# A change to a kernel

A Trainium2 kernel in Tile for eight cores. Each change is traced through the code before it is run; then its result is given, and at the end why.

## The inputs

From the reference program:

~~~python
kernel_name = 'mk_adaln_ffn_d1_seqx_r4_720240'
~~~

The reference program's inputs, by name, type and shape, before any split over the cores:

~~~text
x: bfloat16 [8, 256, 512]
cond_2048: bfloat16 [8, 512]
L0_cond_Wq: bfloat16 [256, 256]
L0_cond_Wk: bfloat16 [256, 256]
L0_cond_Wv: bfloat16 [256, 256]
L0_cond_b: bfloat16 [1]
L0_ffn_w1: bfloat16 [2048, 512]
L0_ffn_b1: bfloat16 [2048]
L0_ffn_ln_g: bfloat16 [2048]
L0_ffn_ln_b: bfloat16 [2048]
L0_ffn_w2: bfloat16 [512, 2048]
L0_ffn_b2: bfloat16 [512]
~~~

## The kernel

This version passes the check below.

~~~python
import contextlib
from concourse import bass, mybir
from concourse.kernels.custom_comms.mesh import tile_mesh_allgather_device
AF = mybir.ActivationFunctionType
ALU = mybir.AluOpType
AX = mybir.AxisListType
BF = mybir.dt.bfloat16
F32 = mybir.dt.float32
F16 = mybir.dt.float16
I16 = mybir.dt.int16
ENG = mybir.EngineType
NCORE = 8
RG = [list(range(NCORE))]
C = 256
T = 512
INNER = 2048
EPS = 1e-5
QFLOOR = 1e-5 * (1e-5 ** 0.5)
F16_MAGIC = 1536.0
NG = 4
R, J = 64, 2
W, D = INNER // J, T // J
FILL = 384
def input_shard_spec():
    s = ("core_a", "core_b", "hbm")
    return {
        "x": (s, None, None),
        "cond_2048": (s, None),
        "L0_ffn_w1": (s, None),
        "L0_ffn_w2": (None, s),
    }
def kernel(tc, ins, outs):
    nc = tc.nc
    V, S, G, PE = nc.vector, nc.scalar, nc.gpsimd, nc.tensor
    out = outs[0]
    x, mask = ins["x"], ins["cond_2048"]
    def after(inst, earlier, why):
        tc.add_manual_dep(
            inst.ins, earlier.ins.name,
            mybir.DependencyInfo(mybir.DependencyClass.Sync, mybir.DependencyReason.DATA), reason=why)
    with contextlib.ExitStack() as st:
        cp = st.enter_context(tc.sbuf_pool(name="const", bufs=1))
        wp = st.enter_context(tc.sbuf_pool(name="work", bufs=2))
        ps_s = st.enter_context(tc.psum_pool(name="ps_s", bufs=2))
        ps_av = st.enter_context(tc.psum_pool(name="ps_av", bufs=1))
        ps_m = st.enter_context(tc.psum_pool(name="ps_m", bufs=3))
        st.enter_context(tc.manual_schedule(engines={ENG.PE, ENG.Activation, ENG.DVE, ENG.Pool}))
        cache = {}
        def tile(name, shape, dt):
            if name not in cache:
                cache[name] = cp.tile(shape, dt, name=name)
            return cache[name]
        def misc(shape, dt, name):
            return ps_m.tile(shape, dt, name=name, tag="misc")
        wq = {n: tile("w_" + n, [128, 2, C], BF) for n in ("Wq", "Wk", "Wv")}
        xs = tile("xs", [128, 2, T], BF)
        w1s = tile("w1s", [128, 2, T], BF)
        w2s = tile("w2s", [128, 4, 256], BF)
        mrow = tile("mrow", [4, 128], BF)
        def load_w(e, n, ob):
            e.dma_start(out=wq[n][:, ob], in_=ins["L0_cond_" + n][ob * 128:(ob + 1) * 128, :])
        load_w(nc.sync, "Wq", 0)
        load_w(nc.scalar, "Wk", 0)
        for a in range(2):
            (nc.sync, nc.scalar)[a].dma_start(out=xs[:, a], in_=x[0, a * 128:(a + 1) * 128, :])
        nc.sync.dma_start(out=wq["Wv"][:], in_=ins["L0_cond_Wv"].rearrange("(a p) c -> p a c", p=128))
        nc.sync.dma_start(out=mrow[:], in_=mask.rearrange("o (a p) -> (o a) p", p=128))
        nc.sync.dma_start(out=w1s[:], in_=ins["L0_ffn_w1"].rearrange("(a p) t -> p a t", p=128))
        nc.sync.dma_start(out=w2s[:], in_=ins["L0_ffn_w2"].rearrange("(a p) t -> p a t", p=128))
        load_w(nc.sync, "Wq", 1)
        load_w(nc.sync, "Wk", 1)
        ident = tile("ident", [128, 128], BF)
        identf = tile("identf", [128, 128], F32)
        ident16 = tile("ident16", [128, 128], F16)
        ones = tile("ones", [128, 128], F32)
        warm = tile("warm", [128, T], BF)
        nhalf = tile("nhalf", [128, 1], F32)
        nmagic = tile("nmagic", [128, 1], F32)
        bsum = tile("bsum", [128, 128], F32)
        wTq = tile("wTq", [128, 2, 16, 32], BF)
        wTk = tile("wTk", [128, 2, 16, 32], BF)
        wTv = tile("wTv", [128, 2, C], BF)
        vaug = tile("vaug", [128, 4, 16, 32], BF)
        V.memset(warm[:], 0.0)
        G.memset(ones[:], 1.0)
        G.affine_select(identf[:], ones[:], pattern=[[-1, 128]], compare_op=ALU.is_equal,
                        fill=0.0, base=0, channel_multiplier=1)
        V.memset(wTq[:].rearrange("p a b c -> p (a b c)"), 0.0)
        V.tensor_copy(ident[:], identf[:])
        V.memset(wTk[:].rearrange("p a b c -> p (a b c)"), 0.0)
        G.memset(vaug[:].rearrange("p a b c -> p (a b c)"), 0.0)
        G.memset(nhalf[:], -0.5)
        G.memset(nmagic[:], -F16_MAGIC)
        G.tensor_copy(ident16[:], identf[:])
        bv = bsum[:].rearrange("p (j r) -> p j r", j=J)
        G.tensor_tensor(bv, identf[:, 0:R].unsqueeze(1).to_broadcast([128, J, R]),
                        identf[:, R:2 * R].unsqueeze(1).to_broadcast([128, J, R]), ALU.add)
        wps = ps_s.tile([128, 2, T], F32, name="sc", tag="sc")
        for i in range(9):
            PE.matmul(wps[:, 0], warm[:, :128], warm[:], start=True, stop=True)
        def w_transposed(n, ob, dst, pad, evac):
            p = misc([128, 2, 128], BF, "wT_ps")
            for cb in range(2):
                PE.transpose(p[:, cb], wq[n][:, ob, cb * 128:(cb + 1) * 128], ident[:])
            if pad:
                evac(dst[:, :, ob * 8:(ob + 1) * 8, 0:16], p[:].rearrange("p a (h d) -> p a h d", d=16))
            else:
                evac(dst[:, :, ob * 128:(ob + 1) * 128], p[:])
        QT = tile("QT", [128, 4, T], BF)
        KT = tile("KT", [128, 4, T], BF)
        def proj(sg, w, dst):
            p = misc([128, T], F32, "pj_ps")
            for kc in range(2):
                PE.matmul(p[:], w[:, kc, sg * 4:(sg + 1) * 4, :], xs[:, kc], start=kc == 0, stop=kc == 1)
            return lambda evac: evac(dst[:, sg], p[:])
        mcol = tile("mcol", [128, 4], F32)
        def mask_column():
            p = misc([128, 4], BF, "mcol_ps")
            PE.transpose(p[:], mrow[:], ident[:4, :4])
            V.tensor_copy(mcol[:], p[:])
            V.tensor_copy(vaug[:, :, :, 16:17], mcol[:].unsqueeze(2).unsqueeze(3).to_broadcast([128, 4, 16, 1]))
        def vproj(tt):
            p = misc([128, C], F32, "v_ps")
            for kc in range(2):
                PE.matmul(p[:], xs[:, kc, tt * 128:(tt + 1) * 128], wTv[:, kc], start=kc == 0, stop=kc == 1)
            V.tensor_scalar(vaug[:, tt, :, 0:16], p[:].rearrange("p (h d) -> p h d", d=16),
                            mcol[:, tt:tt + 1], None, ALU.mult)
        asum = tile("asum", [128, 2], F32)
        W1T = tile("W1T", [128, 8, 4, 256], BF)
        W2T = tile("W2T", [128, 8, 2, T], BF)
        wmean = tile("wmean", [128, 2], F32)
        wm127 = tile("wm127", [128, 2], F32)
        asums = tile("asums", [128, 8, 2], F32)
        thr = tile("thr", [128, 2], F32)
        nthr = tile("nthr", [128, 2], F32)
        gate = []
        def weight_sum(i, w):
            V.tensor_reduce(asum[:, i:i + 1], w[:].rearrange("p a b -> p (a b)"), AX.X, ALU.add,
                            apply_absolute_value=True)
        def weight_means():
            p = misc([128, 8, 2], F32, "as_ps")
            PE.matmul(p[:], ones[:], asums[:], start=True, stop=True)
            V.tensor_reduce(wmean[:], p[:].rearrange("p r f -> p f r"), AX.X, ALU.add)
            V.tensor_scalar(wmean[:], wmean[:], 1.0 / (INNER * T), 1e-5, ALU.mult, ALU.max)
            V.tensor_scalar(thr[:], wmean[:], 0.5, None, ALU.mult)
            V.tensor_scalar(nthr[:], wmean[:], -0.5, None, ALU.mult)
            V.tensor_scalar(wm127[:], wmean[:], 1.0 / 127.0, None, ALU.mult)
        def ternary(i, w):
            pos = wp.tile([128, 1024], BF, name="pos")
            neg = wp.tile([128, 1024], BF, name="neg")
            tern = tile(f"tern{i}", [128, 1024], BF)
            wf = w[:].rearrange("p a b -> p (a b)")
            V.tensor_scalar(pos[:], wf, thr[:, i:i + 1], None, ALU.is_gt)
            V.tensor_scalar(neg[:], wf, nthr[:, i:i + 1], None, ALU.is_lt)
            V.tensor_tensor(tern[:], pos[:], neg[:], ALU.subtract)
        def ternary_T(i, nb):
            p = misc([128, 1024], BF, "tern_ps")
            tv = cache[f"tern{i}"][:].rearrange("p (a b) -> p a b", a=nb)
            nk = 1024 // nb // 128
            pv = p[:].rearrange("p (k b) -> p k b", k=nk)
            for a in range(nb):
                for k in range(nk):
                    PE.transpose(pv[:, k, a * 128:(a + 1) * 128], tv[:, a, k * 128:(k + 1) * 128], ident[:])
            gate[:] = [V.tensor_copy(tile(f"mine{i}", [128, 1024], BF)[:], p[:])]
        def weights_exchange():
            with tc.collective(replica_groups=RG, shared_outs=[W1T[:], W2T[:]], sems=2) as cc:
                for i, dst in enumerate((W1T, W2T)):
                    cc.remote_dma_broadcast_einops(dst[:].rearrange("p r k c -> p r (k c)"), cache[f"mine{i}"][:],
                                                   remote_sem=cc.sems[i], repeat="R p f -> S p R f")
                for i, dst in enumerate((W1T, W2T)):
                    cc.wait_inc(cc.sems[i], 16, acquire=[dst[:]])
        def late(out_ap, in_ap):
            after(nc.sync.dma_start(out=out_ap, in_=in_ap), gate[0], "weights first")
        b1 = tile("b1", [128, INNER], BF)
        lng = tile("lng", [128, W], BF)
        lnb = tile("lnb", [128, W], BF)
        xr = tile("xr", [128, NG, D], BF)
        br = tile("br", [128, D], BF)
        xb = tile("xb", [128, NG, D], F32)
        def late_loads():
            late(b1[:], ins["L0_ffn_b1"][:].unsqueeze(0).to_broadcast([128, INNER]))
            for t, n in ((lng, "L0_ffn_ln_g"), (lnb, "L0_ffn_ln_b")):
                for j in range(J):
                    late(t[j * R:(j + 1) * R, :], ins[n][j * W:(j + 1) * W].unsqueeze(0).to_broadcast([R, W]))
            for j in range(J):
                sl, dl = slice(j * R, (j + 1) * R), slice(j * D, (j + 1) * D)
                late(xr[sl], x[0].rearrange("(g r) t -> r g t", r=R)[:, :, dl])
                late(br[sl], ins["L0_ffn_b2"][dl].unsqueeze(0).to_broadcast([R, D]))
        def residual():
            G.tensor_tensor(xb[:], xr[:], br[:].unsqueeze(1).to_broadcast([128, NG, D]), ALU.add)
        steps = [(sg, kt, hp) for sg in range(4) for kt in range(4) for hp in range(2)]
        scs, avs, pts = {}, {}, {}
        def scores(n, fill=False):
            if n >= len(steps):
                return
            sg, kt, hp = steps[n]
            scs[n] = ps_s.tile([128, 2, T], F32, name="sc", tag="sc")
            if fill:
                PE.matmul(scs[n][:, 0, 0:FILL], ident[:], xs[:, 0, 0:FILL], start=True, stop=True)
            for hh in range(2):
                j = hp * 2 + hh
                PE.matmul(scs[n][:, hh], KT[32 * j:32 * j + 32, sg, kt * 128:(kt + 1) * 128],
                          QT[32 * j:32 * j + 32, sg, :], start=True, stop=True)
        def exp(n):
            pts[n] = wp.tile([128, 2, T], BF, name="pt", bufs=4)
            S.activation(pts[n][:], scs.pop(n)[:], AF.Exp, scale=0.25)
        def values(n):
            sg, kt, hp = steps[n]
            if (kt, hp) == (0, 0):
                avs[sg] = ps_av.tile([128, 4, 4, 32], F32, name="av", tag="av")
            pt = pts.pop(n)
            for hh in range(2):
                h = hp * 2 + hh
                for qt in range(4):
                    PE.matmul(avs[sg][:, qt, h, :], pt[:, hh, qt * 128:(qt + 1) * 128], vaug[:, kt, sg * 4 + h, :],
                              start=(kt == 0 and h == 0 and qt == 0), stop=kt == 3, skip_group_check=True)
        def col(g, name):
            return tile(f"{name}{g}", [128, 1], F32)[:]
        def normalize(g):
            p = avs[g]
            yT = tile(f"yT{g}", [128, 4, R], BF)
            rec = wp.tile([128, 4, 4, 1], F32, name="rec")
            V.reciprocal(rec[:], p[:, :, :, 16:17])
            V.tensor_tensor(yT[:].rearrange("p q (h d) -> p q h d", d=16), p[:, :, :, 0:16],
                            rec[:].to_broadcast([128, 4, 4, 16]), ALU.mult)
        def quant(qs, amax):
            V.tensor_scalar(qs, amax, QFLOOR, 1.0 / 127.0, ALU.max, ALU.mult)
            V.reciprocal(qs, qs)
        def rows(g):
            yc = misc([128, T], BF, "yc_ps")
            for qt in range(4):
                for j in range(J):
                    PE.transpose(yc[j * R:(j + 1) * R, qt * 128:(qt + 1) * 128], cache[f"yT{g}"][:, qt], ident[:])
            V.tensor_reduce(col(g, "am"), yc[:], AX.X, ALU.max, apply_absolute_value=True)
            quant(col(g, "qs"), col(g, "am"))
            S.activation(tile(f"ja{g}", [128, T], BF)[:], yc[:], AF.Square, accum_out=col(g, "ssq"))
        def quantize(g):
            qb = misc([128, R], F32, "qb_ps")
            PE.matmul(qb[:], col(g, "qs")[:R].to_broadcast([R, 128]), identf[:R, :R], start=True, stop=True)
            yi = wp.tile([128, 4, R], I16, name="yi")
            V.tensor_tensor(yi[:], cache[f"yT{g}"][:], qb[:].unsqueeze(1).to_broadcast([128, 4, R]), ALU.mult)
            V.tensor_copy(tile(f"xq{g}", [128, 4, R], BF)[:], yi[:])
        def rsqrt(dst, msq, n):
            G.tensor_scalar(dst, msq, 1.0 / n, EPS, ALU.mult, ALU.add)
            G.tensor_tensor(dst, dst, nhalf[:], ALU.pow)
        def dequant(dq, amax, k):
            V.tensor_scalar(dq, dq, amax, 1e-5, ALU.mult, ALU.max)
            V.tensor_scalar(dq, dq, wm127[:, k:k + 1], None, ALU.mult)
        def scale1_pool(g):
            rsqrt(col(g, "dq"), col(g, "ssq"), T)
        def scale1(g):
            dequant(col(g, "dq"), col(g, "am"), 0)
            V.reciprocal(col(g, "rdq"), col(g, "dq"))
            V.tensor_scalar(tile(f"dg{g}", [128, R], BF)[:], ident[:, :R], col(g, "rdq"), None, ALU.mult)
            V.tensor_scalar(col(g, "hd"), col(g, "dq"), 0.5, None, ALU.mult)
        f1ps = {}
        def ffn1(g, c, ks, wide=False):
            if ks[0] == 0:
                if wide:
                    if c == 0:
                        f1ps[g, "w"] = ps_s.tile([128, 2, T], F32, name="sc", tag="sc")
                    f1ps[g, c] = f1ps[g, "w"][:, c]
                else:
                    f1ps[g, c] = misc([128, 512], F32, "f1_ps")[:]
            p = f1ps[g, c]
            for k in ks:
                for j in range(J):
                    c0 = j * W + c * 512
                    if k < 4:
                        lhsT, rhs = cache[f"xq{g}"][:, k], W1T[:, c0 // 256:c0 // 256 + 2, k, :]
                    else:
                        lhsT, rhs = cache[f"dg{g}"][:], b1[:, c0:c0 + 512]
                    PE.matmul(p[j * R:(j + 1) * R], lhsT, rhs, start=k == 0, stop=k == 4)
        def tanh(g, c):
            p = f1ps[g, c]
            th = wp.tile([128, 512], BF, name="th", bufs=3)
            S.activation(th[:], p, AF.Tanh, scale=col(g, "hd"))
            V.scalar_tensor_tensor(tile(f"u{g}", [128, W], BF)[:, c * 512:(c + 1) * 512], th[:], 1.0, p,
                                   ALU.add, ALU.mult)
        def gelu(g):
            S.activation(tile(f"g{g}", [128, W], BF)[:], cache[f"u{g}"][:], AF.Gelu, scale=col(g, "hd"),
                         accum_out=tile(f"sm{g}", [128, 2], F32)[:, 0:1])
        def gelu_sq(g):
            S.activation(tile(f"jb{g}", [128, W], BF)[:], cache[f"g{g}"][:], AF.Square,
                         accum_out=cache[f"sm{g}"][:, 1:2])
        def ln_stats(g):
            p = misc([128, 2], F32, "xs_ps")
            PE.matmul(p[:], bsum[:], cache[f"sm{g}"][:], start=True, stop=True)
            nmu, e2, var = col(g, "nmu"), col(g, "e2"), col(g, "var")
            V.tensor_scalar(nmu, p[:, 0:1], -1.0 / INNER, None, ALU.mult)
            V.tensor_scalar(e2, p[:, 1:2], 1.0 / INNER, EPS, ALU.mult, ALU.add)
            V.scalar_tensor_tensor(var, nmu, nmu, e2, ALU.mult, ALU.subtract, reverse1=True)
            G.tensor_tensor(var, var, nhalf[:], ALU.pow)
        def ln_norm(g):
            V.tensor_scalar(tile(f"hn{g}", [128, W], BF)[:], cache[f"g{g}"][:], col(g, "nmu"), col(g, "var"),
                            ALU.add, ALU.mult)
        def ln_gain(g, E):
            E.tensor_tensor(cache[f"hn{g}"][:], cache[f"hn{g}"][:], lng[:], ALU.mult)
        def ln_bias(g, E):
            E.tensor_tensor(cache[f"hn{g}"][:], cache[f"hn{g}"][:], lnb[:], ALU.add)
        def absmax(g):
            V.tensor_reduce(col(g, "a2"), cache[f"hn{g}"][:], AX.X, ALU.max, apply_absolute_value=True)
        def absmax_rows(g):
            t = misc([1, 128], F32, "am_ps")
            PE.transpose(t[:], col(g, "a2"), identf[:])
            mr = wp.tile([1, R], F32, name="mr")
            V.tensor_reduce(mr[:], t[:].rearrange("o (j r) -> o r j", j=J), AX.X, ALU.max)
            p = misc([128, 1], F32, "am2_ps")
            for j in range(J):
                PE.matmul(p[j * R:(j + 1) * R], mr[:], ones[0:1, 0:1], start=True, stop=True)
            V.tensor_copy(col(g, "a2"), p[:])
            quant(col(g, "q2"), col(g, "a2"))
        def hn_sq(g):
            S.activation(cache[f"jb{g}"][:], cache[f"hn{g}"][:], AF.Square, accum_out=col(g, "s2"))
        def scale2_pool(g):
            p = misc([128, 1], F32, "xs_ps")
            PE.matmul(p[:], bsum[:], col(g, "s2"), start=True, stop=True)
            V.tensor_copy(col(g, "s2"), p[:])
            rsqrt(col(g, "d2"), col(g, "s2"), INNER)
        def scale2(g):
            dequant(col(g, "d2"), col(g, "a2"), 1)
        NB = W // 128
        def hq(g):
            V.tensor_scalar(tile(f"hq{g}", [128, W], F16)[:], cache[f"hn{g}"][:], col(g, "q2"), F16_MAGIC,
                            ALU.mult, ALU.add)
        def hT(g, split, wide=False):
            if wide:
                p = ps_s.tile([128, NB, 128], F16, name="hT_ps", tag="sc")
            else:
                p = misc([128, NB, 128], F16, "hT_ps")
            for b in range(NB):
                PE.transpose(p[:, b], cache[f"hq{g}"][:, b * 128:(b + 1) * 128], ident16[:])
            t = tile(f"hT{g}", [128, NB, 128], BF)
            n = NB - split
            V.tensor_scalar(t[:, :n], p[:, :n], -F16_MAGIC, None, ALU.add)
            if split:
                S.activation(t[:, n:], p[:, n:], AF.Identity, bias=nmagic[:])
        f2ps = {}
        def ffn2(g, wide=False):
            p = ps_s.tile([128, D], F32, name="f2_ps", tag="sc") if wide else misc([128, D], F32, "f2_ps")
            f2ps[g] = p
            n = 0
            for b in range(NB):
                for j in range(J):
                    it = j * NB + b
                    for jj in range(J):
                        PE.matmul(p[jj * R:(jj + 1) * R], cache[f"hT{g}"][:, b, j * R:(j + 1) * R],
                                  W2T[:, it // 2, it % 2, jj * D:(jj + 1) * D],
                                  start=n == 0, stop=n == NB * J - 1)
                    n += 1
        def output(g):
            V.scalar_tensor_tensor(tile(f"o{g}", [128, D], BF)[:], f2ps[g][:], col(g, "d2"), xb[:, g],
                                   ALU.mult, ALU.add)
        oall = [tile(f"oall{g}", [128, 8, D], BF) for g in range(NG)]
        def send(cc, g):
            cc.remote_dma_broadcast_einops(oall[g][:], cache[f"o{g}"][:], remote_sem=cc.sems[g],
                                           repeat="R p f -> S p R f")
            cc.wait_inc(cc.sems[g], 16, acquire=[oall[g][:]])
            for j in range(J):
                (nc.sync, nc.scalar)[j].dma_start(
                    out=out[:, g * R:(g + 1) * R, j * D:(j + 1) * D].rearrange("b r d -> r b d"),
                    in_=oall[g][j * R:(j + 1) * R])
        w_transposed("Wq", 0, wTq, True, V.tensor_copy)
        w_transposed("Wk", 0, wTk, True, S.copy)
        weight_sum(0, w1s)
        eq = proj(0, wTq, QT)
        ek = proj(0, wTk, KT)
        eq(S.copy)
        ek(V.tensor_copy)
        for ob in range(2):
            w_transposed("Wv", ob, wTv, False, V.tensor_copy)
        scores(0)
        scores(1)
        mask_column()
        vproj(0)
        weight_sum(1, w2s)
        tile_mesh_allgather_device(tc, asums[:], asum[:], "R p f -> S p R f", replica_groups=RG)
        vproj(1)
        def project(sg, w, dst):
            proj(sg, w, dst)(V.tensor_copy)
        plan = {
            0: [lambda: vproj(2)],
            1: [lambda: vproj(3), lambda: project(1, wTq, QT)],
            2: [lambda: project(1, wTk, KT)],
            3: [weight_means, lambda: ternary(0, w1s)],
            4: [lambda: ternary(1, w2s)],
            5: [lambda: ternary_T(0, 2)],
            6: [lambda: ternary_T(1, 4), weights_exchange, late_loads],
            7: [lambda: w_transposed("Wq", 1, wTq, True, V.tensor_copy),
                lambda: w_transposed("Wk", 1, wTk, True, V.tensor_copy)],
            8: [lambda: normalize(0), lambda: project(2, wTq, QT)],
            9: [lambda: rows(0), lambda: project(2, wTk, KT)],
            10: [lambda: scale1_pool(0), lambda: quantize(0), lambda: scale1(0)],
            11: [lambda: project(3, wTq, QT)],
            12: [lambda: project(3, wTk, KT)],
            13: [],
            14: [lambda: ffn1(0, 0, (0, 1, 2, 3))],
            15: [lambda: ffn1(0, 0, (4,))],
            16: [lambda: tanh(0, 0), lambda: normalize(1), lambda: ffn1(0, 1, (0, 1, 2))],
            17: [lambda: rows(1), lambda: ffn1(0, 1, (3, 4))],
            18: [lambda: tanh(0, 1), lambda: scale1_pool(1), lambda: quantize(1), lambda: scale1(1)],
            19: [lambda: ffn1(1, 0, (0, 1, 2))],
            20: [lambda: ffn1(1, 0, (3, 4))],
            21: [lambda: tanh(1, 0), lambda: ffn1(1, 1, (0, 1, 2))],
            22: [lambda: ffn1(1, 1, (3, 4))],
            23: [lambda: tanh(1, 1)],
            24: [lambda: normalize(2), lambda: gelu(0), lambda: gelu(1), lambda: gelu_sq(0), lambda: gelu_sq(1)],
            25: [lambda: rows(2), lambda: ln_stats(0), lambda: ln_norm(0), lambda: ln_gain(0, G),
                 lambda: quantize(2)],
            26: [lambda: ln_stats(1), lambda: ln_norm(1), lambda: ln_gain(1, V), lambda: ln_bias(1, V),
                 lambda: scale1_pool(2), lambda: scale1(2), lambda: ln_bias(0, G), lambda: ffn1(2, 0, (0, 1, 2))],
            27: [lambda: absmax(1), lambda: ffn1(2, 0, (3, 4))],
            28: [lambda: tanh(2, 0), lambda: absmax_rows(1), lambda: hq(1), lambda: ffn1(2, 1, (0, 1, 2))],
            29: [residual, lambda: ffn1(2, 1, (3, 4)), lambda: absmax(0)],
            30: [lambda: tanh(2, 1), lambda: hT(1, 0), lambda: absmax_rows(0), lambda: hq(0)],
            31: [],
        }
        for n in range(32):
            exp(n)
            scores(n + 2, fill=8 <= n < 12)
            values(n)
            for piece in plan[n]:
                piece()
        normalize(3)
        gelu(2)
        rows(3)
        gelu_sq(2)
        ffn2(1)
        quantize(3)
        hT(0, 0)
        scale1_pool(3)
        hn_sq(1)
        scale1(3)
        ffn1(3, 0, (0, 1, 2, 3, 4), wide=True)
        ffn1(3, 1, (0, 1, 2, 3, 4), wide=True)
        ln_stats(2)
        ln_norm(2)
        ln_gain(2, V)
        tanh(3, 0)
        ffn2(0)
        tanh(3, 1)
        gelu(3)
        hn_sq(0)
        gelu_sq(3)
        ln_bias(2, V)
        scale2_pool(1)
        scale2(1)
        absmax(2)
        scale2_pool(0)
        absmax_rows(2)
        ln_stats(3)
        scale2(0)
        ln_norm(3)
        with tc.collective(replica_groups=RG, shared_outs=[o[:] for o in oall], sems=NG) as cc:
            output(1)
            send(cc, 1)
            output(0)
            send(cc, 0)
            ln_gain(3, V)
            hn_sq(2)
            ln_bias(3, V)
            hq(2)
            hT(2, 4)
            scale2_pool(2)
            absmax(3)
            ffn2(2)
            hn_sq(3)
            absmax_rows(3)
            hq(3)
            hT(3, 4, wide=True)
            scale2(2)
            output(2)
            scale2_pool(3)
            scale2(3)
            send(cc, 2)
            ffn2(3, wide=True)
            output(3)
            send(cc, 3)
~~~

## The check

Each version is built for the chip and then run in the instruction-level simulator with its race detector on. The run must end, and the outputs must be finite and agree with the reference within bounds. A version can fail by a data race, a semaphore race, a deadlock, NaN or inf, wrong values, a read of memory that it has not written, or a refusal by the build. The simulator fills memory that was never written with NaN and refuses most reads of bytes that still belong to an earlier tile. Tile gives a tile its slot at its first write; tiles of one tag take their slots in the order in which the code first writes them, while other ready work may be reordered; a deadlock over slots is found when the kernel is built.

## Change 1, to the kernel above

~~~diff
--- before.py
+++ after.py
@@ -96,8 +96,9 @@
         G.tensor_tensor(bv, identf[:, 0:R].unsqueeze(1).to_broadcast([128, J, R]),
                         identf[:, R:2 * R].unsqueeze(1).to_broadcast([128, J, R]), ALU.add)
         wps = ps_s.tile([128, 2, T], F32, name="sc", tag="sc")
-        for i in range(9):
-            PE.matmul(wps[:, 0], warm[:, :128], warm[:], start=True, stop=True)
+        def warm_up(n):
+            for i in range(n):
+                PE.matmul(wps[:, 0], warm[:, :128], warm[:], start=True, stop=True)
         def w_transposed(n, ob, dst, pad, evac):
             p = misc([128, 2, 128], BF, "wT_ps")
             for cb in range(2):
@@ -226,6 +227,7 @@
         def quant(qs, amax):
             V.tensor_scalar(qs, amax, QFLOOR, 1.0 / 127.0, ALU.max, ALU.mult)
             V.reciprocal(qs, qs)
+        ycs = {}
         def rows(g):
             yc = misc([128, T], BF, "yc_ps")
             for qt in range(4):
@@ -233,7 +235,9 @@
                     PE.transpose(yc[j * R:(j + 1) * R, qt * 128:(qt + 1) * 128], cache[f"yT{g}"][:, qt], ident[:])
             V.tensor_reduce(col(g, "am"), yc[:], AX.X, ALU.max, apply_absolute_value=True)
             quant(col(g, "qs"), col(g, "am"))
-            S.activation(tile(f"ja{g}", [128, T], BF)[:], yc[:], AF.Square, accum_out=col(g, "ssq"))
+            ycs[g] = yc
+        def rows_sq(g):
+            S.activation(tile(f"ja{g}", [128, T], BF)[:], ycs[g][:], AF.Square, accum_out=col(g, "ssq"))
         def quantize(g):
             qb = misc([128, R], F32, "qb_ps")
             PE.matmul(qb[:], col(g, "qs")[:R].to_broadcast([R, 128]), identf[:R, :R], start=True, stop=True)
@@ -360,15 +364,17 @@
                 (nc.sync, nc.scalar)[j].dma_start(
                     out=out[:, g * R:(g + 1) * R, j * D:(j + 1) * D].rearrange("b r d -> r b d"),
                     in_=oall[g][j * R:(j + 1) * R])
+        warm_up(4)
         w_transposed("Wq", 0, wTq, True, V.tensor_copy)
         w_transposed("Wk", 0, wTk, True, S.copy)
-        weight_sum(0, w1s)
+        warm_up(2)
         eq = proj(0, wTq, QT)
         ek = proj(0, wTk, KT)
         eq(S.copy)
         ek(V.tensor_copy)
         for ob in range(2):
             w_transposed("Wv", ob, wTv, False, V.tensor_copy)
+        weight_sum(0, w1s)
         scores(0)
         scores(1)
         mask_column()
@@ -378,101 +384,98 @@
         vproj(1)
         def project(sg, w, dst):
             proj(sg, w, dst)(V.tensor_copy)
+        L = lambda f, *a: (lambda: f(*a))
         plan = {
-            0: [lambda: vproj(2)],
-            1: [lambda: vproj(3), lambda: project(1, wTq, QT)],
-            2: [lambda: project(1, wTk, KT)],
-            3: [weight_means, lambda: ternary(0, w1s)],
-            4: [lambda: ternary(1, w2s)],
-            5: [lambda: ternary_T(0, 2)],
-            6: [lambda: ternary_T(1, 4), weights_exchange, late_loads],
-            7: [lambda: w_transposed("Wq", 1, wTq, True, V.tensor_copy),
-                lambda: w_transposed("Wk", 1, wTk, True, V.tensor_copy)],
-            8: [lambda: normalize(0), lambda: project(2, wTq, QT)],
-            9: [lambda: rows(0), lambda: project(2, wTk, KT)],
-            10: [lambda: scale1_pool(0), lambda: quantize(0), lambda: scale1(0)],
-            11: [lambda: project(3, wTq, QT)],
-            12: [lambda: project(3, wTk, KT)],
-            13: [],
-            14: [lambda: ffn1(0, 0, (0, 1, 2, 3))],
-            15: [lambda: ffn1(0, 0, (4,))],
-            16: [lambda: tanh(0, 0), lambda: normalize(1), lambda: ffn1(0, 1, (0, 1, 2))],
-            17: [lambda: rows(1), lambda: ffn1(0, 1, (3, 4))],
-            18: [lambda: tanh(0, 1), lambda: scale1_pool(1), lambda: quantize(1), lambda: scale1(1)],
-            19: [lambda: ffn1(1, 0, (0, 1, 2))],
-            20: [lambda: ffn1(1, 0, (3, 4))],
-            21: [lambda: tanh(1, 0), lambda: ffn1(1, 1, (0, 1, 2))],
-            22: [lambda: ffn1(1, 1, (3, 4))],
-            23: [lambda: tanh(1, 1)],
-            24: [lambda: normalize(2), lambda: gelu(0), lambda: gelu(1), lambda: gelu_sq(0), lambda: gelu_sq(1)],
-            25: [lambda: rows(2), lambda: ln_stats(0), lambda: ln_norm(0), lambda: ln_gain(0, G),
-                 lambda: quantize(2)],
-            26: [lambda: ln_stats(1), lambda: ln_norm(1), lambda: ln_gain(1, V), lambda: ln_bias(1, V),
-                 lambda: scale1_pool(2), lambda: scale1(2), lambda: ln_bias(0, G), lambda: ffn1(2, 0, (0, 1, 2))],
-            27: [lambda: absmax(1), lambda: ffn1(2, 0, (3, 4))],
-            28: [lambda: tanh(2, 0), lambda: absmax_rows(1), lambda: hq(1), lambda: ffn1(2, 1, (0, 1, 2))],
-            29: [residual, lambda: ffn1(2, 1, (3, 4)), lambda: absmax(0)],
-            30: [lambda: tanh(2, 1), lambda: hT(1, 0), lambda: absmax_rows(0), lambda: hq(0)],
-            31: [],
+            1: [L(vproj, 2)],
+            2: [L(vproj, 3), L(project, 1, wTq, QT)],
+            3: [L(project, 1, wTk, KT)],
+            5: [weight_means, L(ternary, 0, w1s), L(ternary, 1, w2s)],
+            8: [L(ternary_T, 0, 2), L(normalize, 0)],
+            9: [L(ternary_T, 1, 4), weights_exchange, late_loads],
+            10: [L(rows, 0), L(w_transposed, "Wq", 1, wTq, True, V.tensor_copy)],
+            11: [L(w_transposed, "Wk", 1, wTk, True, V.tensor_copy)],
+            12: [L(rows_sq, 0), L(quantize, 0), L(scale1_pool, 0), L(project, 2, wTq, QT)],
+            13: [L(project, 2, wTk, KT), L(scale1, 0)],
+            14: [L(project, 3, wTq, QT)],
+            15: [L(project, 3, wTk, KT)],
+            16: [L(normalize, 1), L(ffn1, 0, 0, (0, 1, 2))],
+            17: [L(ffn1, 0, 0, (3, 4)), L(rows, 1)],
+            18: [L(tanh, 0, 0), L(ffn1, 0, 1, (0, 1, 2))],
+            19: [L(rows_sq, 1), L(quantize, 1), L(scale1_pool, 1), L(ffn1, 0, 1, (3, 4))],
+            20: [L(tanh, 0, 1), L(scale1, 1), L(ffn1, 1, 0, (0, 1, 2))],
+            21: [L(ffn1, 1, 0, (3, 4))],
+            22: [L(tanh, 1, 0), L(ffn1, 1, 1, (0, 1, 2))],
+            23: [L(ffn1, 1, 1, (3, 4))],
+            24: [L(tanh, 1, 1), L(normalize, 2)],
+            25: [L(gelu, 0), L(gelu, 1), L(gelu_sq, 0), L(gelu_sq, 1), L(rows, 2), L(ln_stats, 0), L(ln_norm, 0),
+                 L(ln_gain, 0, G), L(ln_stats, 1), L(ln_norm, 1), L(ln_gain, 1, V), L(ln_bias, 1, V)],
+            26: [L(rows_sq, 2), L(quantize, 2), L(scale1_pool, 2), L(ln_bias, 0, G), L(scale1, 2), L(absmax, 1)],
+            27: [L(ffn1, 2, 0, (0, 1, 2))],
+            28: [L(ffn1, 2, 0, (3, 4)), L(absmax_rows, 1), L(hq, 1)],
+            29: [L(tanh, 2, 0), L(ffn1, 2, 1, (0, 1, 2)), L(absmax, 0)],
+            30: [L(hT, 1, 0), L(ffn1, 2, 1, (3, 4)), L(absmax_rows, 0), L(hq, 0), residual],
+            31: [L(tanh, 2, 1)],
         }
         for n in range(32):
             exp(n)
-            scores(n + 2, fill=8 <= n < 12)
+            scores(n + 2, fill=3 <= n < 15)
             values(n)
-            for piece in plan[n]:
+            for piece in plan.get(n, ()):
                 piece()
         normalize(3)
         gelu(2)
         rows(3)
+        hT(0, 0)
+        rows_sq(3)
+        quantize(3)
+        scale1_pool(3)
         gelu_sq(2)
+        ffn1(3, 0, (0, 1, 2, 3), wide=True)
+        scale1(3)
+        ffn1(3, 0, (4,), wide=True)
+        ffn1(3, 1, (0, 1, 2, 3, 4), wide=True)
+        tanh(3, 0)
+        ln_stats(2)
+        tanh(3, 1)
+        ln_norm(2)
         ffn2(1)
-        quantize(3)
-        hT(0, 0)
-        scale1_pool(3)
+        ln_gain(2, V)
+        gelu(3)
+        gelu_sq(3)
         hn_sq(1)
-        scale1(3)
-        ffn1(3, 0, (0, 1, 2, 3, 4), wide=True)
-        ffn1(3, 1, (0, 1, 2, 3, 4), wide=True)
-        ln_stats(2)
-        ln_norm(2)
-        ln_gain(2, V)
-        tanh(3, 0)
+        hn_sq(0)
+        ln_bias(2, V)
+        ln_stats(3)
+        absmax(2)
+        ln_norm(3)
+        absmax_rows(2)
         ffn2(0)
-        tanh(3, 1)
-        gelu(3)
-        hn_sq(0)
-        gelu_sq(3)
-        ln_bias(2, V)
+        ln_gain(3, V)
         scale2_pool(1)
+        ln_bias(3, V)
+        hn_sq(2)
+        absmax(3)
+        hn_sq(3)
         scale2(1)
-        absmax(2)
-        scale2_pool(0)
-        absmax_rows(2)
-        ln_stats(3)
-        scale2(0)
-        ln_norm(3)
+        hq(2)
         with tc.collective(replica_groups=RG, shared_outs=[o[:] for o in oall], sems=NG) as cc:
             output(1)
             send(cc, 1)
+            absmax_rows(3)
+            hT(2, 4)
+            hq(3)
+            scale2_pool(0)
+            hT(3, 4, wide=True)
+            ffn2(2)
+            ffn2(3, wide=True)
+            scale2_pool(2)
+            scale2(0)
             output(0)
             send(cc, 0)
-            ln_gain(3, V)
-            hn_sq(2)
-            ln_bias(3, V)
-            hq(2)
-            hT(2, 4)
-            scale2_pool(2)
-            absmax(3)
-            ffn2(2)
-            hn_sq(3)
-            absmax_rows(3)
-            hq(3)
-            hT(3, 4, wide=True)
             scale2(2)
+            scale2_pool(3)
             output(2)
-            scale2_pool(3)
+            send(cc, 2)
             scale2(3)
-            send(cc, 2)
-            ffn2(3, wide=True)
             output(3)
             send(cc, 3)
~~~

### Trace

1. Hunks, in order.
 - `warm_up(n)`: the nine matmuls into `wps` (tag sc) become a function.
 - `rows`/`rows_sq`: the Square that read `yc` (tag misc) moves to its own function, with the tile kept in `ycs[g]`.
 - Prologue: `warm_up(4)`, `warm_up(2)`, and `weight_sum(0, w1s)` moved later.
 - `plan`: pieces moved among the 32 steps. This touches tags misc (3 slots), sc (2) and av (1). Missing steps are handled by `plan.get(n, ())`, and `fill` runs for 3 <= n < 15.
 - Tail and collective: reordered pieces. Semaphores `cc.sems[g]` keep index g.

2. `warm_up`. Is `wps` written safely? `warm` is zeroed by `V.memset(warm[:], 0.0)` earlier. All six matmuls precede `scores(0)`, `wps` takes one sc slot, `scores(0)` the other, and `scores(1)` the first again once the matmuls are done. Nothing reads `wps`. Closed.

3. `yc` held longer. Does misc run out with three slots? At g=0, `yc` is claimed at step 10, with one `wT_ps` at 10 and one at 11. Each `wT_ps` is freed by its DVE copies, and `rows_sq(0)` precedes `quantize(0)` at 12. At g=1, `yc` and the f1 tile of (0,0) coexist at 17. `tanh(0, 0)` frees the latter at 18, the f1 tile of (0,1) comes, and `qb` is third at 19. At g=2, step 25 holds `yc` with two `xs_ps`, and `rows_sq(2)` comes before `qb`. At g=3, `yc`, the `hT_ps` of `hT(0, 0)` and then `qb` make at most three.

4. Step 30: the f1 tile of (2,1), claimed at 29, is held until `tanh(2, 1)` at 31, while `hT_ps`, `am_ps` and `am2_ps` are claimed. Would strict rotation give `am2_ps` the held slot? In the passing tail, `ffn2(1)` holds a misc tile across many later claims until `output(1)`, so slots come from those that are free. `hT_ps` is freed by the `V.tensor_scalar` in `hT`, so a slot exists.

5. Producers under the moved pieces.
 - `vproj(2)` at 1 and `vproj(3)` at 2 precede `values(4)` and `values(6)`.
 - `project(1, ...)` at 2 and 3 precedes `scores(8)`, issued at 6.
 - Block-1 transposes at 10 and 11 precede `project(2, ...)` at 12 and 13, and `scores(16)` is issued at 14.
 - `project(3, ...)` at 14 and 15 precedes `scores(24)`, issued at 22.
 - `weight_means` at 5 precedes `scale1(0)` at 13.
 - `ternary` at 5 precedes `ternary_T` at 8 and 9.
 - `ssq` from `rows_sq` precedes each `scale1_pool`.
 No read of unwritten bytes appears.

6. Tag av has `bufs=1`. `steps` has 8 entries per `sg`, so `values(8)` has (sg,kt,hp) = (1,0,0) and runs `avs[sg] = ps_av.tile(...)`, whose first write is its first matmul. The loop runs `values(n)` before `for piece in plan.get(n, ())`. So the tile of sg=0 is still to be read by `normalize(0)` in step 8, which holds the only slot. PE at `values(8)` therefore waits for DVE's two reads in `normalize(0)`: `V.reciprocal(rec[:], p[:, :, :, 16:17])` and the multiply. Can DVE reach those reads?

7. DVE order in step 8. Before, the list was `normalize(0)` then `project(2, wTq, QT)`: the DVE reads came first and needed only `values(0..7)`. Now it is `[L(ternary_T, 0, 2), L(normalize, 0)]`. `ternary_T(0, 2)` issues eight `PE.transpose(pv[:, k, ...], ...)` and then `gate[:] = [V.tensor_copy(..., p[:])]`. The transposes are written after the 8 matmuls of `values(8)`.
 - PE order: `scores(10)`, `values(8)` (waits for the av release), eight transposes.
 - DVE order: `tensor_copy` of `tern_ps` (waits for the transposes), then `normalize(0)`, which gives the av release.
 The chain is: `values(8)` needs `normalize(0)`, which follows the copy, which needs transposes that follow `values(8)`. That is a cycle.

8. Can something break the cycle? `tc.manual_schedule(engines={ENG.PE, ENG.Activation, ENG.DVE, ENG.Pool})` names both PE and DVE, which indicates that the written order is kept on them. The body of that call is not printed. The Trainium skill's TensorE page says that only LDWEIGHTS is pulled ahead while matmuls stay in program order, and a transpose is a matmul. A second av slot does not exist, and sg=1 writes a new tile. ACT offers no way out, since `normalize` is only `V.` operations. The cycle stands.

9. The other two borders. At step 16, `normalize(1)` is first, before `ffn1`. At step 24, `tanh(1, 1)` precedes `normalize(2)`. Its DVE operation needs the f1 tile finished by `ffn1(1, 1, (3, 4))` at 23 and an ACT Tanh after `exp(24)`, whose scores were issued at 22. Neither needs PE work after `values(24)`, so both are clear. `normalize(3)` follows the loop.

10. Fill and tail. A fill matmul writes columns 0..383 of `scs[n][:, 0]` and is overwritten by a later `start=True` matmul on the same in-order PE. In the tail, two held `f2_ps` tiles leave one misc slot, and `absmax_rows(2)` and `scale2_pool(1)` precede `output(1)`. `am_ps` is freed by the reduce before `am2_ps` is needed, so one slot is enough for either. Inside the collective, f2(0) and f2(2) plus one `xs_ps` for `scale2_pool(2)` make three. In sc, the wide `hT_ps` and the wide f2 use two. Each `send` follows its `output`.

11. Weighing. The new operands and the semaphore use show no fault. The slot cycle of step 7 does not depend on timing: with one av slot and written order on PE and DVE, `values(8)` and `normalize(0)` wait on each other. Such a slot deadlock is met at build, ahead of any value. The remaining doubt is the unprinted body of `manual_schedule`: a scheduler free to move the transposes ahead of `values(8)` would avoid the cycle. The forecast is a deadlock.

Verdict before the run: it deadlocks (chance of passing: 13 in 100).

### Result

The version deadlocked.

~~~text
concourse.bass_interp.DeadlockException: Deadlock detected!
Tile av_381 (needed by I-382, InstMatmult from kernel.py::216) is waiting for a slot of tag 'av' (without tag= or offset=, a tile's tag is its name) of pool 'ps_av' (bufs=1); all of that tag's slots are held by av_235.
If the tiles on a line above must be live at the same time, raise bufs= for their tag or give some of them another tag.
Core 0, ins I-383, InstMatmult from kernel.py::216 deadlocked waiting for instruction I-382, InstMatmult from kernel.py::216 to start in instruction I-383
Core 0, ins I-384, InstMatmult from kernel.py::216 deadlocked waiting for instruction I-383, InstMatmult from kernel.py::216 to start in instruction I-384
Core 0, ins I-386, InstMatmult from kernel.py::216 deadlocked waiting for instruction I-384, InstMatmult from kernels/tile_own_b
~~~

## Trying a fix

Step 7 found it: the message's I-382 is likely the first matmul of `values(8)`, its `av_381` waiting for the sole `av` slot (bufs=1), held by `av_235`. The repair must put the reads of `normalize(0)` ahead of the copy in `ternary_T(0, 2)` on DVE.

~~~diff
--- before.py
+++ after.py
@@ -391,5 +391,5 @@
             3: [L(project, 1, wTk, KT)],
             5: [weight_means, L(ternary, 0, w1s), L(ternary, 1, w2s)],
-            8: [L(ternary_T, 0, 2), L(normalize, 0)],
+            8: [L(normalize, 0), L(ternary_T, 0, 2)],
             9: [L(ternary_T, 1, 4), weights_exchange, late_loads],
             10: [L(rows, 0), L(w_transposed, "Wq", 1, wTq, True, V.tensor_copy)],
~~~

With `normalize(0)` first, its DVE reads need only `values(0)` to `values(7)`, so the slot is released and PE can reach the transposes. The borders at 16 and 24 are clear already. The swap claims no new tile. The remaining risk is a fault that the deadlock hid, in the misc slots of the tail or the reordered collective; a recount there finds at most three misc tiles and two sc tiles live, so a pass is likely. Chance of passing: 88 in 100.

The patched version passed the check.

The patched version passed, so swapping the two pieces of step 8 removes the deadlock and no hidden fault showed; it was not run on a chip. It cures the fault and gives up only the written order of the two, with the copy of `tern_ps` now behind the reads of `normalize(0)`. "The repair must put" is too strong: issuing `ternary_T(0, 2)` in an earlier step, ahead of `values(8)`, would also break the cycle.

## Why change 1 failed

The rule that decides the case: with `bufs=1` for `ps_av`, the first write of a new `av` tile waits until the old tile's last reads are done, so those reads must not stand behind work that itself waits for that write, as PE work written after it does. The slot limit comes from the code and the message; the DVE half comes from the written order.

Before the change, `normalize(0)` led the step 8 list, ahead of any DVE work that needed later PE work.

On a chip. The build stops while the instructions are being ordered, so no program exists and nothing reaches a chip.

The trace in hindsight. The forecast was right, and by the right cause: step 7 decided it, with step 6 giving the single slot.

Step 10 is false where it says "two held f2_ps tiles leave one misc slot" for `absmax_rows(2)`. That call is written before `ffn2(0)`, so one `f2_ps` tile is held and two slots remain; two are held at `scale2_pool(1)`. The deadlock does not depend on this, and the patched version passed with that tail unchanged.

Step 8 rested on the unprinted body of `manual_schedule`. The result settles that doubt: the transposes were not moved ahead of `values(8)`.

To carry over. When pieces are reordered around a tag with `bufs=1` under a manual schedule, check that the reads freeing the old tile do not queue behind an operation on their engine that needs work held up by the new tile's first write, such as work written after it on the same in-order engine. An operation that needs only other work may stand ahead of them, as `tanh(1, 1)` does before `normalize(2)` at step 24.
